# A change to a kernel

A Trainium2 kernel in raw Bass. Each change is traced through the code before it is run; then its result is given, and at the end why.

## The inputs

From the reference program:

~~~python
kernel_name = 'mk_decoder_preln_d2_seqx_r4_122df2'
~~~

The reference program's inputs, by name, type and shape:

~~~text
x: float32 [4, 512, 512]
fside_BxS2xS2_0: float32 [4, 512, 512]
ctx_1024: float32 [4, 512, 256]
fside_BxSx2_0: float32 [4, 512, 2]
L0_attn_conv_w: float32 [512, 1, 4]
L0_attn_conv_b: float32 [512]
L0_attn_xproj_w: float32 [160, 512]
L0_attn_dtproj_w: float32 [512, 128]
L0_attn_dtproj_b: float32 [512]
L0_attn_A_log: float32 [512, 16]
L0_attn_D_skip: float32 [512]
L0_ffn_W_router: float32 [512, 8]
L0_ffn_We_gate: float32 [8, 512, 352]
L0_ffn_We_up: float32 [8, 512, 352]
L0_ffn_We_down: float32 [8, 352, 512]
L0_ffn_Ws_gate: float32 [512, 704]
L0_ffn_Ws_up: float32 [512, 704]
L0_ffn_Ws_down: float32 [704, 512]
L1_attn_Wq: float32 [512, 2048]
L1_attn_Wk: float32 [512, 2048]
L1_attn_Wv: float32 [512, 2048]
L1_attn_conv_q_w: float32 [2048, 4]
L1_attn_conv_q_b: float32 [2048]
L1_attn_conv_k_w: float32 [2048, 4]
L1_attn_conv_k_b: float32 [2048]
L1_attn_conv_v_w: float32 [2048, 4]
L1_attn_conv_v_b: float32 [2048]
L1_attn_Wfa: float32 [512, 128]
L1_attn_Wfb: float32 [128, 2048]
L1_attn_A_log: float32 [16]
L1_attn_dt_bias: float32 [2048]
L1_attn_Wb: float32 [512, 16]
L1_attn_Wga: float32 [512, 128]
L1_attn_Wgb: float32 [128, 2048]
L1_attn_o_norm_w: float32 [128]
L1_attn_Wo: float32 [2048, 512]
L1_xattn_Wq: float32 [512, 512]
L1_xattn_Wkv: float32 [256, 1024]
L1_xattn_Wout: float32 [512, 512]
L1_xattn_bout: float32 [512]
L1_ffn_w1: float32 [1408, 512]
L1_ffn_w2: float32 [1408, 512]
L1_ffn_w3: float32 [512, 1408]
~~~

## The kernel

This version passes the check below. Parts that the changes do not touch are left out, as marked.

~~~python
from contextlib import ExitStack
import concourse.bass as bass
from concourse import mybir
F32 = mybir.dt.float32
BF16 = mybir.dt.bfloat16
U32 = mybir.dt.uint32
U16 = mybir.dt.uint16
ALU = mybir.AluOpType
ACT = mybir.ActivationFunctionType
AX = mybir.AxisListType.X
P = 128
B, S, D = 4, 512, 512
T = B * S
NT = T // P
DT = D // P
# ... lines 16 to 22 left out
    def sb(self, name, shape, dt=F32):
        return self.enter_context(self.nc.sbuf_tensor(f"{self.phase}_{name}", shape, dt))
    def ps(self, name, shape, dt=F32):
        return self.enter_context(self.nc.psum_tensor(f"{self.phase}_{name}", shape, dt))
    def sem(self, name):
        return self.nc.alloc_semaphore(f"{self.phase}_{name}")
# ... lines 29 to 136 left out
STATE, RANK, TAPS = 16, 128, 4
def selective_scan_layer(nc, g):
    with Scope(nc, "scan") as outer:
        hT = outer.sb("hT", [P, DT, T])
# ... lines 141 to 195 left out
            w_loaded = sc.sem("w_loaded")
# ... lines 197 to 283 left out
            steps = sc.sb("steps", [P, S])
# ... lines 285 to 355 left out
                        last = dve.tensor_scalar(d_diag[:, k, :], g["ident"][:], d_skip[:, k:k + 1], None, ALU.mult)
# ... lines 357 to 363 left out
                        def add(k):
                            xs = g["x"][:, bass.ds(b * TPB, TPB), k * P:(k + 1) * P]
                            dve.wait_ge(y_turned, b * DT + k + 1)
                            dve.tensor_tensor(xs, yT_ps[k % 2][:], xs, ALU.add).then_inc(y_added, 1)
# ... lines 368 to 387 left out
                        def turn(k):
                            i = b * DT + k
                            pe.wait_ge(y_copied, 2 + i + 1)
                            pe.wait_ge(y_added, i + 1)
                            for t in range(TPB):
                                last = pe.transpose(yT_ps[k % 2][:, t, :], y[:, k % 2, t * P:(t + 1) * P], g["ident"][:])
                            last.then_inc(y_turned, 1)
# ... lines 395 to 407 left out
def smooth_quant_layer(nc, g):
    with Scope(nc, "sq_h") as outer:
        hT = outer.sb("hT", [P, DT, T])
        layer_norm(nc, g, "sq", hT)
        KT = (DT, INNER // P)
# ... lines 413 to 424 left out
            qT = [sc.sb("xqT", [P, DT, S], BF16), sc.sb("wqT", [P, DT, S], BF16)]
# ... lines 426 to 428 left out
            silu = sc.sb("silu", [P, KT[1], S])
            up = sc.sb("up", [P, KT[1], S])
            actT = sc.sb("actT", [P, KT[1], S])
            back = sc.sb("back", [P, S])
# ... lines 433 to 435 left out
            w_loaded = sc.sem("w_loaded")
# ... lines 437 to 448 left out
            silu_done = sc.sem("silu_done")
# ... lines 450 to 597 left out
        hT = outer.sb("hT", [P, DT, T])
# ... lines 599 to 673 left out
            silu = sc.sb("silu", [P, 2, S])
# ... lines 675 to 680 left out
            silu_done = sc.sem("silu_done")
            act_done = sc.sem("act_done")
            out_done = sc.sem("out_done")
            out_added = sc.sem("out_added")
# ... lines 685 to 751 left out
                        def add(c):
                            for t in range(TPB):
                                i = c * TPB + t
                                dve.wait_ge(out_done, 2 * PER + (e * B + c) * TPB + t + 1)
                                dve.scalar_tensor_tensor(g["x"][:, i, :], out_ps[t][:], combine[:, i, bass.ds(e, 1)],
                                                         g["x"][:, i, :], ALU.mult, ALU.add).then_inc(out_added, 1)
# ... lines 758 to 763 left out
HEADS, K = 16, 128
L2_EPS, O_EPS = 1e-6, 1e-5
CHUNK = P
CHUNKS = S // CHUNK
HALVES = [1, 2, 4, 8, 16, 32, 64]
# ... lines 769 to 771 left out
        hT = outer.sb("hT", [P, DT, T])
        faT = outer.sb("faT", [P, T])
# ... lines 774 to 778 left out
def low_rank(nc, g, hT, faT, gaT, neg_a):
    with Scope(nc, "low") as sc:
# ... lines 781 to 783 left out
        beta = sc.sb("beta", [HEADS, T])
# ... lines 785 to 787 left out
        w_loaded = sc.sem("w_loaded")
# ... lines 789 to 794 left out
        with nc.Block() as block:
# ... lines 796 to 825 left out
            def _(dve):
                dve.wait_ge(a_exp, 1)
                dve.tensor_scalar(neg_a[:], neg_a[:], -1.0, None, ALU.mult)
                for c in range(B):
                    dve.wait_ge(f_done, c + 1)
                    dve.tensor_copy(faT[:, c * S:(c + 1) * S], f_ps[c % 2][:]).then_inc(copied, 1)
                    dve.tensor_copy(gaT[:, c * S:(c + 1) * S], g_ps[c % 2][:]).then_inc(copied, 1)
def delta_heads(nc, g, hT, faT, gaT, neg_a):
    NL = len(HALVES)
    PAD = TAPS - 1
    N = HEADS * B
    with Scope(nc, "delta_rule") as sc:
# ... lines 838 to 841 left out
        head_params = sc.sb("head_params", [P, 8])
        o_norm = sc.sb("o_norm", [P, 1])
        eps = sc.sb("eps", [P, 3])
        w_qkv = [sc.sb(f"w{i}", [P, DT, K]) for i in range(3)]
# ... lines 846 to 852 stand in the diff
        raw = [sc.sb(f"raw{i}", [P, PAD + S]) for i in range(3)]
        qkv = [[sc.sb(f"qkv{i}_{j}", [P, S]) for i in range(3)] for j in range(2)]
        q_n, k_n, vb = zip(*qkv)
        square = [raw[0][:, PAD:PAD + S], raw[1][:, PAD:PAD + S]]
        inv_norm = [sc.sb(f"inv_norm{i}", [P, S]) for i in range(2)]
        kb = sc.sb("kb", [P, S])
# ... lines 859 to 868 left out
        v_rows = [sc.sb(f"v_rows{j}", [P, CHUNKS, K]) for j in range(2)]
        gate = [sc.sb(f"gate{j}", [P, S]) for j in range(2)]
        QT = [sc.sb(f"QT{j}", [P, CHUNKS, CHUNK]) for j in range(2)]
        L_small = [sc.sb(f"L_small{j}", [P, CHUNKS, CHUNK]) for j in range(2)]
        L_large = [sc.sb(f"L_large{j}", [P, CHUNKS, CHUNK]) for j in range(2)]
        kb_state = [sc.sb(f"kb_state{j}", [P, S]) for j in range(2)]
        q_state = [sc.sb(f"q_state{j}", [P, S]) for j in range(2)]
        k_rows = [sc.sb(f"k_rows{j}", [P, CHUNKS, K]) for j in range(2)]
# ... lines 877 to 884 stand in the diff
        o_square = sc.sb("o_square", [P, S])
        o_inv = o_square
        o_gated = sc.sb("o_gated", [P, S])
        proj_ps = [sc.ps(f"proj{i}", [P, CHUNKS, CHUNK]) for i in range(2)]
        level_ps = [sc.ps(f"level{i}", [P, CHUNKS, CHUNK]) for i in range(2)]
# ... lines 890 to 892 left out
        out_ps = [seq_ps[:].rearrange("p a b -> p (a b)"), o_ps[:]]
# ... lines 894 to 896 left out
        eps_made = sc.sem("eps_made")
# ... lines 898 to 908 stand in the diff
        u1_done = sc.sem("u1_done")
# ... lines 910 to 913 left out
        vb_done = sc.sem("vb_done")
        q_normed = sc.sem("q_normed")
        k_normed = sc.sem("k_normed")
# ... lines 917 to 921 left out
        level_read = sc.sem("level_read")
# ... lines 923 to 931 left out
        to_state = sc.sem("to_state")
# ... lines 933 to 936 left out
        o_ready = sc.sem("o_ready")
# ... lines 938 to 954 stand in the diff
                 (13, "WT", "W", None, COPY_A, 4, 5),
                 (15, "R", "WT", "L_large", COPY_A, 5, 5),
                 (15, "RT", "L_large", "WT", COPY_V, 5, 5),
                 (17, "W", "RT", "W", SUB, 6, 6),
# ... lines 959 to 968 left out
        def flat(ap):
            return ap[:].rearrange("p a b -> p (a b)")
# ... lines 971 to 974 left out
        def pipeline(engine, *stages):
            def step(h, b, of):
                for s in range(SLOTS):
                    for d in reversed(of):
                        stages[d](s, h + (b - d) // B, (b - d) % B)
            depth = len(stages)
            for b in range(B):
                step(0, b, [d for d in range(depth) if d <= b])
            with engine.Fori(1, HEADS) as h:
                for b in range(B):
                    step(h, b, range(depth))
            for b in range(depth - 1):
                step(HEADS, b, range(b + 1, depth))
# ... lines 988 to 994 stand in the diff
                for i, name in enumerate("qkv"):
                    w, bias = ((g["conv_q_w"], g["conv_q_b"]), (g["conv_k_w"], g["conv_k_b"]), (g["conv_v_w"], g["conv_v_b"]))[i]
                    sp.dma_start(conv_w[i][:], w.rearrange("(h p) j -> p h j", p=P)).then_inc(params_loaded, 16)
                    sp.dma_start(conv_b[i][:], bias).then_inc(params_loaded, 16)
                sp.dma_start(dt_bias[:], g["dt_bias"]).then_inc(params_loaded, 16)
# ... lines 1000 to 1014 stand in the diff
                            sp.dma_start(w_gb[:], g["kda_wgb"][:, bass.ds(h * K, K)]).then_inc(wg_loaded, 16)
                        elif b == 2:
                            if later:
                                sp.wait_ge(out_done, TPB * B * h)
                            sp.dma_start(w_o[:], g["kda_wo"][bass.ds(h * K, K), :]).then_inc(wo_loaded, 16)
                load_head(0, False)
                with sp.Fori(1, HEADS) as h:
                    load_head(h, True)
                sp.wait_ge(params_loaded, 16 * 8)
# ... lines 1024 to 1030 stand in the diff
                for j in range(2):
                    for buf in (QT[j], L_small[j], L_large[j]):
# ... lines 1033 to 1037 left out
                for i, s in enumerate(HALVES):
# ... lines 1039 to 1042 left out
                    pool.affine_select(out=m, in_=m, compare_op=ALU.is_ge, fill=0.0, base=s - 1,
                                       pattern=[[0, CHUNKS], [2 * s, CHUNK // (2 * s)], [0, s]], channel_multiplier=-1)
                pool.drain()
# ... lines 1046 to 1057 stand in the diff
                        i = (slot - LEVEL_SLOT) // 2
                        s = HALVES[i]
                        first = halves(suffix[:], s, 0)
                        if i > 0:
                            pool.wait_ge(suffix_done, NL * n + i)
                            if i == 1:
                                pool.wait_ge(k_normed, n + 1)
                            pool.wait_ge(level_done, (NL + 1) * n + i)
                            pool.tensor_tensor(halves(k_first[:, i % 2, :], s, 0), halves(k_n[p][:], s, 0), first,
                                               ALU.mult).then_inc(k_ready, 1)
                            pool.wait_ge(k_ready, (NL - 1) * n + i)
                            pool.wait_ge(prefix_done, NL * n + i)
# ... lines 1070 to 1073 left out
                        pool.tensor_tensor(first, first, whole_second, ALU.mult).then_inc(suffix_done, 1)
                    elif slot == STATE_SLOT:
                        pool.wait_ge(suffix_done, NL * (n + 1))
                        pool.wait_ge(proj_read, PROJ * n)
                        pool.tensor_tensor(k_state[:], k_n[p][:], suffix[:], ALU.mult).then_inc(k_state_done, 1)
                        pool.wait_ge(prefix_done, NL * (n + 1))
                        pool.tensor_tensor(kb_state[p][:], kb[:], prefix[:], ALU.mult)
# ... lines 1081 to 1089 stand in the diff
                act.wait_ge(masks_made, 1)
                act.wait_ge(eps_made, 1)
                act.wait_ge(act_params_made, 1)
                def front(slot, h, b):
                    n, p = h * B + b, b % 2
                    if slot == 0 and b == 0:
                        act.drain()
                        act.activation(head_params[:], act_params[:, h, :], ACT.Copy)
                        act.drain()
                    if slot == 0:
                        act.wait_ge(proj_done, PROJ * n + DECAY + 1)
# ... lines 1101 to 1121 stand in the diff
                        act.activation(inv_norm[0][:], flat(bank(Q_NORM, p)), ACT.Ln, bias=eps[:, 0:1],
# ... lines 1123 to 1137 stand in the diff
                            act.wait_ge(o_ready, n - 1)
                        act.activation(gate[p][:], flat(bank(GATE, p)), ACT.Sigmoid).then_inc(proj_read, 1)
                def middle(slot, h, b):
                    n, p = h * B + b, b % 2
# ... lines 1142 to 1147 stand in the diff
                            act.activation(inv[name][:], inv_ps[i % 2][:], ACT.Copy).then_inc(inv_copied, 1)
                def back(slot, h, b):
                    n = h * B + b
                    if slot < 3 * CHUNKS and slot % 3 == 1:
                        c = slot // 3
                        act.wait_ge(vd_done, CHUNKS * n + c + 1)
                        act.wait_ge(to_state, CHUNKS * n + c)
                        act.activation(vd[:], seq_ps[:, 1, :], ACT.Copy).then_inc(vd_copied, 1)
                    elif slot == SQUARE_SLOT:
# ... lines 1157 to 1166 stand in the diff
            @block.vector
            def _(dve):
# ... lines 1169 to 1178 left out
                def front(slot, h, b):
                    n, p = h * B + b, b % 2
                    def take(i):
# ... lines 1182 to 1187 left out
                        last.then_inc(level_read, 1)
# ... lines 1189 to 1194 left out
                    if slot == 0:
                        dve.wait_ge(proj_read, PROJ * n + DECAY + 1)
                        dve.scalar_tensor_tensor(az[:], z[:], -1.0, z[:], ALU.mult, ALU.max).then_inc(abs_done, 1)
                        dve.wait_ge(exp_done, n + 1)
# ... lines 1199 to 1227 stand in the diff
                        dve.wait_ge(q_normed, n + 1)
                        second_halves(0)
                    elif LEVEL_SLOT <= slot < LEVEL_SLOT + 2 * NL and (slot - LEVEL_SLOT) % 2 == 0:
                        i = (slot - LEVEL_SLOT) // 2
                        whole_first = halves(prefix[:], HALVES[i], 0)[:, :, HALVES[i] - 1:HALVES[i]].to_broadcast([P, S // (2 * HALVES[i]), HALVES[i]])
                        dve.wait_ge(suffix_done, NL * n + i + 1)
                        dve.wait_ge(level_done, (NL + 1) * n + i + 1)
                        if i == 0 and not first_steps(n):
                            dve.wait_ge(to_state, CHUNKS * (n - 1))
# ... lines 1237 to 1240 left out
                        if i == 0:
                            dve.copy_predicated(QT[p][:], diag_bits, level_ps[0][:]).then_inc(level_read, 1)
# ... lines 1243 to 1249 left out
                def middle(slot, h, b):
                    n, p = h * B + b, b % 2
                    for i, (at, name, left, right, by, _, _) in enumerate(steps):
                        if at == slot and by != COPY_A:
                            dve.wait_ge(inv_done, NS * n + i + 1)
                            if by == COPY_V:
                                dve.tensor_copy(inv[name][:], inv_ps[i % 2][:]).then_inc(inv_added, 1)
                            else:
                                dve.tensor_tensor(X[p][:], X[p][:], inv_ps[i % 2][:],
                                                  ALU.add if by == ADD else ALU.subtract).then_inc(inv_added, 1)
                def back(slot, h, b):
# ... lines 1261 to 1281 left out
                    elif slot > OUT_SLOT and (slot - OUT_SLOT) % 2 == 1 and slot < OUT_SLOT + 2 * TPB:
                        t = (slot - OUT_SLOT) // 2
                        xr = g["x"][:, b * TPB + t, :]
                        dve.wait_ge(out_done, TPB * n + t + 1)
                        dve.tensor_tensor(xr, xr, out_ps[t % 2], ALU.add).then_inc(out_added, 1)
                pipeline(dve, front, middle, back)
            @block.tensor
            def _(pe):
                pe.wait_ge(masks_made, 1)
                def free_bank(i, n, p):
                    before = PROJ * n + i - 1
                    if not (first_steps(n) and before <= 0):
                        pe.wait_ge(proj_read, before)
                    return bank(i, p)
# ... lines 1296 to 1312 stand in the diff
                    elif slot == GATE_SLOT:
# ... lines 1314 to 1324 stand in the diff
                        for c in range(CHUNKS):
                            at = slice(c * CHUNK, (c + 1) * CHUNK)
                            last = pe.matmul(level_ps[0][:, c, :], k_n[p][:, at], q_n[p][:, at], start=True, stop=True)
                        last.then_inc(level_done, 1)
                    if LEVEL_SLOT <= slot < LEVEL_SLOT + 2 * NL and (slot - LEVEL_SLOT) % 2 == 0:
                        i = (slot - LEVEL_SLOT) // 2
# ... lines 1331 to 1336 stand in the diff
                            last = pe.matmul(level_ps[(i + 1) % 2][:, c, :], left,
                                             qb_second[:, i % 2, c, :, :].rearrange("p j m -> p (j m)"), start=True, stop=True)
                        last.then_inc(level_done, 1)
                def middle(slot, h, b):
                    n, p = h * B + b, b % 2
                    if slot == 0:
                        pe.wait_ge(k_state_done, n + 1)
                        to = free_bank(K_ROWS, n, p)
# ... lines 1345 to 1350 stand in the diff
                                pe.wait_ge(state_ops_done, n + 1)
                                pe.wait_ge(level_read, (NL + 1) * (n + 1))
# ... lines 1353 to 1361 left out
                def back(slot, h, b):
# ... lines 1363 to 1396 left out
X_HEADS, X_DIM, CTX_DIM = 32, 16, 256
# ... lines 1398 to 1400 left out
PART_PAIRS = [(a, b) for a in range(PARTS) for b in range(PARTS) if a + b < 2 * PARTS - 2]
# ... lines 1402 to 1411 left out
            hT = inner.sb("hT", [P, DT, T])
# ... lines 1413 to 1460 left out
        wq = sc.sb("wq", [P, DT, D])
# ... lines 1462 to 1472 left out
        w_loaded = sc.sem("w_loaded")
# ... lines 1474 to 1476 left out
        v_copied = sc.sem("v_copied")
# ... lines 1478 to 1609 left out
    N = B * DT
# ... lines 1611 to 1622 left out
        out_ps = sc.ps("out_ps", [P, S])
# ... lines 1624 to 1640 left out
        def steps(engine, step):
            for j in range(H):
                step(0, j, j == 0, False)
            with engine.Fori(1, N - 1) as n:
                for j in range(H):
                    step(n, j, False, False)
            for j in range(H):
                step(N - 1, j, False, j == H - 1)
# ... lines 1649 to 1693 left out
                def turn(n, j, i):
                    m = n * H + j
                    pe.wait_ge(exp_done, TPB + TPB * (m + 1))
                    pe.wait_ge((even_copied, odd_copied)[i % 2], 2 * m + i // 2)
                    for q in range(TPB):
                        last = pe.transpose(turned[i % 2][:, q, :], probs[:, j % 2, q, i * P:(i + 1) * P], g["ident"][:])
                    last.then_inc(probs_turned, 1)
# ... lines 1701 to 1711 left out
                def step(n, j, first, last):
                    before = (n, j - 1) if j else (n - 1, H - 1)
                    if first:
                        score(n, j)
                    if not last:
                        score(*((n, j + 1) if j + 1 < H else (n + 1, 0)))
                    for i in range(TPB):
                        turn(n, j, i)
                        if i % 2 == 1 and not first:
                            weigh(*before, i - 1)
                            weigh(*before, i)
                    if last:
                        for i in range(TPB):
                            weigh(n, j, i)
# ... lines 1726 to 1735 left out
                def step(n, j, first, last):
                    m = n * H + j
                    if first:
                        for i in range(TPB):
                            maximum(n, j, i)
                    for i in range(TPB):
                        if not last:
                            maximum(*((n, j + 1) if j + 1 < H else (n + 1, 0)), i)
                        if i % 2 == 1:
                            dve.wait_ge(probs_turned, TPB * m + i + 1)
                            dve.tensor_copy(probsT[:, j % 2, i, :], turned[1][:].rearrange("p a b -> p (a b)")).then_inc(odd_copied, 1)
                    dve.tensor_copy(sums_flat[:, n, j, :], head_sums[:, j % 2, :]).then_inc(sums_copied, 1)
                    if j == 0 and not first:
                        copy_out(n - 1)
                    if last:
                        copy_out(n)
# ... lines 1752 to 1760 left out
                def step(n, j, first, last):
                    m = n * H + j
                    if first:
                        for i in range(TPB):
                            exponent(n, j, i)
                    for i in range(TPB):
                        if i % 2 == 0:
                            act.wait_ge(probs_turned, TPB * m + i + 1)
                            act.activation(probsT[:, j % 2, i, :], turned[0][:].rearrange("p a b -> p (a b)"),
                                           ACT.Copy).then_inc(even_copied, 1)
                        if not last:
                            exponent(*((n, j + 1) if j + 1 < H else (n + 1, 0)), i)
# ... lines 1773 to 1779 left out
        out_ps = [sc.ps(f"out{j}", [P, D]) for j in range(2)]
        w_loaded = sc.sem("w_loaded")
# ... lines 1782 to 1785 left out
        out_done = sc.sem("out_done")
        out_added = sc.sem("out_added")
# ... lines 1788 to 1845 left out
FFN = 1408
FT = FFN // P
FFN_CHUNKS = [(lo, min(S, FFN - lo)) for lo in range(0, FFN, S)]
FC = len(FFN_CHUNKS)
QFLOOR = 1e-5
def bitlinear_layer(nc, g):
    with Scope(nc, "ffn") as outer:
        h = outer.sb("h", [P, NT, D])
        wq = [outer.sb("w1q", [P, DT, FFN], BF16), outer.sb("w2q", [P, DT, FFN], BF16), outer.sb("w3q", [P, FT, D], BF16)]
        w_mean = outer.sb("w_mean", [P, 3])
        normalize_rows(nc, g, "ffn", h)
        with Scope(nc, "ternary") as sc:
# ... lines 1858 to 1860 left out
            inv = sc.sb("inv", [P, 3])
            total = [sc.ps(f"total{i}", [P, 1]) for i in range(3)]
            w_loaded = [sc.sem(f"w_loaded{i}") for i in range(3)]
# ... lines 1864 to 1899 left out
                        pe.matmul(total[i][:], g["ones"][:], part[:, i:i + 1], start=True, stop=True).then_inc(total_done, 1)
# ... lines 1901 to 1910 stand in the diff
            aq = sc.sb("aq", [P, FFN], BF16)
            aqT = sc.sb("aqT", [P, FT, P], BF16)
            xq_ps = sc.ps("xq_ps", [P, DT, P], BF16)
            gate_ps = [sc.ps(f"gate_ps{j}", [P, S]) for j in range(2)]
            up_ps = [sc.ps(f"up_ps{j}", [P, S]) for j in range(2)]
            aq_ps = sc.ps("aq_ps", [P, 2 * DT * 2, P], BF16)
            out_ps = sc.ps("out_ps", [P, D])
            xq_done = sc.sem("xq_done")
            xq_turned = sc.sem("xq_turned")
            xq_copied = sc.sem("xq_copied")
            hidden_done = sc.sem("hidden_done")
            silu_done = sc.sem("silu_done")
            act_done = sc.sem("act_done")
            aq_done = sc.sem("aq_done")
            aq_turned = sc.sem("aq_turned")
# ... lines 1926 to 2003 stand in the diff
    g = {name.removeprefix("in_"): nc.dram_tensor(name, a.shape, mybir.dt.from_np(a.dtype), kind="ExternalInput").ap()
# ... lines 2005 to 2008 left out
    g["beta_dram"] = nc.dram_tensor("beta_dram", (HEADS, T), F32).ap()
# ... lines 2010 to 2012 left out
        g["ident"] = sc.sb("ident", [P, P])
# ... lines 2014 to 2081 left out
~~~

## The check

Each version is built for the chip and then run in the instruction-level simulator with its race detector on. The run must end, and the outputs must be finite and agree with the reference within bounds. A version can fail by a data race, a semaphore race, a deadlock, NaN or inf, wrong values, a read of memory that it has not written, or a refusal by the build. The simulator fills memory that was never written with NaN and refuses most reads of bytes that still belong to an earlier tile.

## Change 1, to the kernel above

~~~diff
--- before.py
+++ after.py
@@ -846,7 +846,7 @@
         w_fb = sc.sb("w_fb", [P, K])
         w_gb = sc.sb("w_gb", [P, K])
         w_o = sc.sb("w_o", [P, D])
-        beta = sc.sb("beta", [P, S])
+        beta = [sc.sb(f"beta{j}", [P, S]) for j in range(2)]
         level_mask = sc.sb("level_mask", [P, NL, S // 2], BF16)
         diag_mask = g["ident"][:].unsqueeze(1).to_broadcast([P, CHUNKS, P])
         diag_bits = g["ident"][:].bitcast(U32).unsqueeze(1).to_broadcast([P, CHUNKS, P])
@@ -877,8 +877,8 @@
         decay_end = [sc.sb(f"decay_end{j}", [P, CHUNKS]) for j in range(2)]
         X = [sc.sb(f"X{j}", [P, CHUNKS, CHUNK]) for j in range(2)]
         inv = {name: sc.sb(name, [P, CHUNKS, CHUNK]) for name in
-               ("LT", "L2", "L2T", "L4", "L4T", "L8T", "WT", "R", "RT", "R2", "R2T")}
-        inv["R4T"] = inv["LT"]
+               ("LT", "L2", "L2T", "L4", "L4T", "L8T", "WT")}
+        inv.update(R=inv["L2"], RT=inv["L2T"], R2=inv["L4"], R2T=inv["L4T"], R4T=inv["LT"])
         state = sc.sb("state", [P, 2, K])
         rhs = sc.sb("rhs", [P, K])
         vd = sc.sb("vd", [P, K])
@@ -898,11 +898,15 @@
         w_loaded = sc.sem("w_loaded")
         wg_loaded = sc.sem("wg_loaded")
         wo_loaded = sc.sem("wo_loaded")
-        beta_loaded = sc.sem("beta_loaded")
+        beta_loaded = [sc.sem(f"beta_loaded{j}") for j in range(2)]
         proj_done = sc.sem("proj_done")
         proj_read = sc.sem("proj_read")
         conv_done = sc.sem("conv_done")
+        conv_v_done = sc.sem("conv_v_done")
         silu_done = sc.sem("silu_done")
+        silu_v_done = sc.sem("silu_v_done")
+        v_turned = sc.sem("v_turned")
+        v_copied = sc.sem("v_copied")
         squared = sc.sem("squared")
         abs_done = sc.sem("abs_done")
         exp_done = sc.sem("exp_done")
@@ -938,17 +942,17 @@
         out_done = sc.sem("out_done")
         out_added = sc.sem("out_added")
         SLOTS = 27
-        NORMS, SCALE, QB_SLOT, LEVEL_SLOT, GATE_SLOT, STATE_SLOT = 7, 8, 11, 12, 18, 26
-        SQUARE_SLOT, NORM_SLOT, LN_SLOT, EXP_SLOT, GATED_SLOT, OUT_SLOT = 12, 13, 14, 16, 17, 18
-        DECAY, V, Q, KEY, Q_NORM, K_NORM, V_ROWS, GATE, K_ROWS, PROJ = range(10)
-        ORDER = (2, 0, 1)
+        QB_SLOT, LEVEL_SLOT, GATE_SLOT, STATE_SLOT = 11, 12, 19, 26
+        V_SLOT = 9
+        SQUARE_SLOT, NORM_SLOT, INV_SLOT, GATED_SLOT, OUT_SLOT = 12, 13, 14, 16, 18
+        DECAY, Q, KEY, V, Q_NORM, K_NORM, GATE, K_ROWS, PROJ = range(9)
         COPY_A, COPY_V, ADD, SUB = "scalar copies", "vector copies", "vector adds", "vector subtracts"
-        steps = [(1, "LT", "L_small", None, COPY_A, 0, 0),
-                 (3, "L2", "LT", "L_small", COPY_A, 1, 0),
-                 (3, "L2T", "L_small", "LT", COPY_V, 1, 0),
-                 (6, "W", "L2T", "W", ADD, 2, 1),
-                 (6, "L4", "L2T", "L2", COPY_A, 2, 1),
-                 (6, "L4T", "L2", "L2T", COPY_V, 2, 2),
+        steps = [(2, "LT", "L_small", None, COPY_A, 0, 0),
+                 (4, "L2", "LT", "L_small", COPY_A, 1, 0),
+                 (4, "L2T", "L_small", "LT", COPY_V, 1, 0),
+                 (7, "W", "L2T", "W", ADD, 2, 1),
+                 (7, "L4", "L2T", "L2", COPY_A, 2, 1),
+                 (7, "L4T", "L2", "L2T", COPY_V, 2, 2),
                  (8, "W", "L4T", "W", ADD, 3, 3),
                  (8, "L8T", "L4", "L4T", COPY_A, 3, 3),
                  (10, "W", "L8T", "W", ADD, 4, 4),
@@ -988,7 +992,7 @@
         def first_steps(n):
             return isinstance(n, int) and n < 2
         def bank(i, p):
-            return proj_ps[(i + p) % 2]
+            return proj_ps[(i + p * PROJ) % 2]
         with nc.Block() as block:
             @block.sync
             def _(sp):
@@ -1000,15 +1004,15 @@
                 sp.dma_start(o_norm[:], g["o_norm_w"]).then_inc(params_loaded, 16)
                 def load_head(h, later):
                     if later:
-                        sp.wait_ge(proj_done, PROJ * (B * h - 1) + KEY + 1)
+                        sp.wait_ge(proj_done, PROJ * (B * h - 1) + V + 1)
                     for w, to in ((g["kda_wq"], w_qkv[0]), (g["kda_wk"], w_qkv[1]), (g["kda_wv"], w_qkv[2])):
                         sp.dma_start(to[:], w.rearrange("(k p) n -> p k n", p=P)[:, :, bass.ds(h * K, K)]).then_inc(w_loaded, 16)
                     sp.dma_start(w_fb[:], g["kda_wfb"][:, bass.ds(h * K, K)]).then_inc(w_loaded, 16)
                     for b in range(B):
-                        if later or b > 0:
-                            sp.wait_ge(vb_done, h * B + b)
-                            sp.wait_ge(k_normed, h * B + b)
-                        sp.dma_start(beta[:], g["beta_dram"][bass.ds(h, 1), b * S:(b + 1) * S].to_broadcast([P, S])).then_inc(beta_loaded, 16)
+                        if later or b > 1:
+                            sp.wait_ge(vb_done, h * B + b - 1)
+                            sp.wait_ge(k_normed, h * B + b - 1)
+                        sp.dma_start(beta[b % 2][:], g["beta_dram"][bass.ds(h, 1), b * S:(b + 1) * S].to_broadcast([P, S])).then_inc(beta_loaded[b % 2], 16)
                         if b == 0:
                             if later:
                                 sp.wait_ge(proj_done, PROJ * (B * h - 1) + GATE + 1)
@@ -1024,7 +1028,8 @@
                 sp.wait_ge(w_loaded, 64 * HEADS)
                 sp.wait_ge(wg_loaded, 16 * HEADS)
                 sp.wait_ge(wo_loaded, 16 * HEADS)
-                sp.wait_ge(beta_loaded, 16 * N)
+                for j in range(2):
+                    sp.wait_ge(beta_loaded[j], 16 * N // 2)
             @block.gpsimd
             def _(pool):
                 pool.memset(level_mask[:], 1.0)
@@ -1046,12 +1051,10 @@
                 pool.nop().then_inc(masks_made, 1)
                 def front(slot, h, b):
                     n, p = h * B + b, b % 2
-                    if slot == 3:
-                        pool.wait_ge(silu_done, 3 * n + 1)
-                        pool.wait_ge(beta_loaded, 16 * (n + 1))
-                        pool.tensor_tensor(vb[p][:], vb[p][:], beta[:], ALU.mult).then_inc(vb_done, 1)
+                    if slot == 4:
+                        pool.drain()
                         pool.memset(suffix[:], 1.0)
-                    elif slot == SCALE:
+                    elif slot == 7:
                         pool.wait_ge(inv_norm_done, 2 * n + 2)
                         pool.tensor_tensor(q_n[p][:], q_n[p][:], inv_norm[0][:], ALU.mult).then_inc(q_normed, 1)
                     elif LEVEL_SLOT <= slot < LEVEL_SLOT + 2 * NL and (slot - LEVEL_SLOT) % 2 == 0:
@@ -1081,9 +1084,15 @@
                         pool.tensor_tensor(q_state[p][:], q_n[p][:], prefix[:], ALU.mult)
                         pool.wait_ge(level_read, (NL + 1) * n + HALVES.index(SMALL))
                         pool.tensor_tensor(X[p][:], diag_mask, L_small[p][:], ALU.subtract).then_inc(state_ops_done, 1)
-                def nothing(slot, h, b):
+                def middle(slot, h, b):
+                    n, p = h * B + b, b % 2
+                    if slot == 4:
+                        pool.wait_ge(silu_v_done, n + 1)
+                        pool.wait_ge(beta_loaded[p], 16 * (h * (B // 2) + b // 2 + 1))
+                        pool.tensor_tensor(vb[p][:], vb[p][:], beta[p][:], ALU.mult).then_inc(vb_done, 1)
+                def back(slot, h, b):
                     pass
-                pipeline(pool, front, nothing, nothing)
+                pipeline(pool, front, middle, back)
             @block.scalar
             def _(act):
                 act.wait_ge(params_loaded, 16 * 8)
@@ -1101,21 +1110,19 @@
                         act.activation(z[:], flat(bank(DECAY, p)), ACT.Identity, bias=head_params[:, 6:7]).then_inc(proj_read, 1)
                         act.wait_ge(abs_done, n + 1)
                         act.activation(e[:], az[:], ACT.Exp, scale=-1.0).then_inc(exp_done, 1)
-                    if slot in (1, 3, 5):
-                        i, use = ORDER[slot // 2], V + slot // 2
-                        act.wait_ge(proj_done, PROJ * n + use + 1)
-                        act.activation(raw[i][:, PAD:PAD + S], flat(bank(use, p)), ACT.Copy)
-                        act.activation(qkv[p][i][:], flat(bank(use, p)), ACT.Identity, bias=head_params[:, i:i + 1],
+                    if slot in (0, 1, 4):
+                        i = min(slot, 2)
+                        act.wait_ge(proj_done, PROJ * n + Q + i + 1)
+                        act.activation(raw[i][:, PAD:PAD + S], flat(bank(Q + i, p)), ACT.Copy)
+                        act.activation(qkv[p][i][:], flat(bank(Q + i, p)), ACT.Identity, bias=head_params[:, i:i + 1],
                                        scale=head_params[:, 3 + i:4 + i]).then_inc(proj_read, 1)
-                    if slot in (2, 4, 6):
-                        turn = slot // 2
-                        i = ORDER[turn - 1]
-                        act.wait_ge(conv_done, 3 * n + turn)
+                    if slot in (1, 3):
+                        i = slot // 2
+                        act.wait_ge(conv_done, 2 * n + i + 1)
                         act.activation(qkv[p][i][:], qkv[p][i][:], ACT.Silu).then_inc(silu_done, 1)
-                        if turn > 1:
-                            act.wait_ge(silu_done, 3 * n + turn)
-                            act.activation(square[i], qkv[p][i][:], ACT.Square).then_inc(squared, 1)
-                    elif slot == NORMS:
+                        act.wait_ge(silu_done, 2 * n + i + 1)
+                        act.activation(square[i], qkv[p][i][:], ACT.Square).then_inc(squared, 1)
+                    elif slot == 5:
                         act.wait_ge(u1_done, n + 1)
                         act.activation(lnu[:], u1[:], ACT.Ln).then_inc(ln_done, 1)
                         act.wait_ge(proj_done, PROJ * n + Q_NORM + 1)
@@ -1123,15 +1130,13 @@
                                        scale=float(K)).then_inc(proj_read, 1)
                         act.wait_ge(proj_done, PROJ * n + K_NORM + 1)
                         act.activation(inv_norm[1][:], flat(bank(K_NORM, p)), ACT.Ln, bias=eps[:, 1:2]).then_inc(proj_read, 1)
-                    elif slot == SCALE:
+                    elif slot == 6:
                         act.wait_ge(proj_read, PROJ * n + K_NORM + 1)
                         for i in (1, 0):
                             act.activation(inv_norm[i][:], inv_norm[i][:], ACT.Exp, scale=-0.5).then_inc(inv_norm_done, 1)
+                    elif slot == 7:
                         act.wait_ge(softplus_done, n + 1)
                         act.activation(prefix[:], lnu[:], ACT.Exp, scale=head_params[:, 7:8]).then_inc(decay_done, 1)
-                    elif slot == LEVEL_SLOT:
-                        act.wait_ge(proj_done, PROJ * n + V_ROWS + 1)
-                        act.activation(v_rows[p][:], bank(V_ROWS, p)[:], ACT.Copy).then_inc(proj_read, 1)
                     elif slot == GATE_SLOT:
                         act.wait_ge(proj_done, PROJ * n + GATE + 1)
                         if not first_steps(n):
@@ -1142,6 +1147,14 @@
                     if slot == 0:
                         act.wait_ge(proj_done, PROJ * n + K_ROWS + 1)
                         act.activation(k_rows[p][:], bank(K_ROWS, p)[:], ACT.Copy).then_inc(proj_read, 1)
+                    elif slot == 2:
+                        act.wait_ge(conv_v_done, n + 1)
+                        act.activation(vb[p][:], vb[p][:], ACT.Silu).then_inc(silu_v_done, 1)
+                    elif slot == V_SLOT:
+                        if not first_steps(n):
+                            act.wait_ge(to_state, CHUNKS * (n - 1))
+                        act.wait_ge(v_turned, n + 1)
+                        act.activation(v_rows[p][:], level_ps[1][:], ACT.Copy).then_inc(v_copied, 1)
                     for i, (at, name, left, right, by, _, _) in enumerate(steps):
                         if at == slot and by == COPY_A:
                             act.wait_ge(inv_done, NS * n + i + 1)
@@ -1157,10 +1170,9 @@
                         act.wait_ge(to_state, CHUNKS * (n + 1))
                         act.wait_ge(o_ready, n)
                         act.activation(o_square[:], o_ps[:], ACT.Square).then_inc(o_squared, 1)
-                    elif slot == LN_SLOT:
+                    elif slot == INV_SLOT:
                         act.wait_ge(o_norm_done, n + 1)
                         act.activation(o_inv[:], flat(seq_ps), ACT.Ln, bias=eps[:, 2:3], scale=1.0 / K)
-                    elif slot == EXP_SLOT:
                         act.drain()
                         act.activation(o_inv[:], o_inv[:], ACT.Exp, scale=-0.5).then_inc(o_inv_done, 1)
                 pipeline(act, front, middle, back)
@@ -1199,29 +1211,29 @@
                         dve.tensor_scalar(u1[:], e[:], 1.0, None, ALU.add).then_inc(u1_done, 1)
                         dve.drain()
                         dve.scalar_tensor_tensor(e[:], u1[:], 1.0, e[:], ALU.subtract, ALU.subtract)
-                    elif slot in (1, 3, 5):
-                        i = ORDER[slot // 2]
-                        dve.wait_ge(proj_read, PROJ * n + V + slot // 2 + 1)
+                    elif slot in (1, 2, 5):
+                        i = min(slot - 1, 2)
+                        dve.wait_ge(proj_read, PROJ * n + Q + i + 1)
                         for back_by in range(1, TAPS):
                             last = dve.scalar_tensor_tensor(qkv[p][i][:], raw[i][:, PAD - back_by:PAD - back_by + S],
                                                             conv_w[i][:, h, PAD - back_by:PAD - back_by + 1], qkv[p][i][:],
                                                             ALU.mult, ALU.add)
                             if back_by < TAPS - 1:
                                 dve.drain()
-                        last.then_inc(conv_done, 1)
-                    elif slot == NORMS:
+                        last.then_inc(conv_v_done if i == 2 else conv_done, 1)
+                    elif slot == 6:
                         dve.wait_ge(ln_done, n + 1)
                         dve.scalar_tensor_tensor(lnu[:], u1[:], 1.0, lnu[:], ALU.is_gt, ALU.mult)
                         dve.drain()
                         dve.tensor_tensor(lnu[:], lnu[:], e[:], ALU.subtract)
                         dve.drain()
                         dve.scalar_tensor_tensor(lnu[:], z[:], 0.0, lnu[:], ALU.max, ALU.add).then_inc(softplus_done, 1)
-                    elif slot == SCALE:
+                    elif slot == 7:
                         dve.wait_ge(inv_norm_done, 2 * n + 1)
                         dve.tensor_tensor(k_n[p][:], k_n[p][:], inv_norm[1][:], ALU.mult)
                         dve.drain()
-                        dve.wait_ge(beta_loaded, 16 * (n + 1))
-                        dve.tensor_tensor(kb[:], k_n[p][:], beta[:], ALU.mult).then_inc(k_normed, 1)
+                        dve.wait_ge(beta_loaded[p], 16 * (h * (B // 2) + b // 2 + 1))
+                        dve.tensor_tensor(kb[:], k_n[p][:], beta[p][:], ALU.mult).then_inc(k_normed, 1)
                     elif slot == QB_SLOT:
                         dve.drain()
                         dve.wait_ge(decay_done, n + 1)
@@ -1296,17 +1308,16 @@
                 def front(slot, h, b):
                     n, p = h * B + b, b % 2
                     tokens = slice(b * S, (b + 1) * S)
-                    if slot == 0:
-                        pe.wait_ge(w_loaded, 64 * (h + 1))
-                        pe.matmul(flat(free_bank(DECAY, n, p)), w_fb[:], faT[:, tokens], start=True, stop=True).then_inc(proj_done, 1)
-                    if slot < 6:
-                        turn, half = divmod(slot, 2)
-                        to = flat(free_bank(V + turn, n, p) if half == 0 else bank(V + turn, p))
-                        for k in range(half * DT // 2, (half + 1) * DT // 2):
-                            last = pe.matmul(to, w_qkv[ORDER[turn]][:, k, :], hT[:, k, tokens], start=(k == 0), stop=(k == DT - 1))
-                        if half == 1:
-                            last.then_inc(proj_done, 1)
-                    elif slot == NORMS:
+                    if slot in (0, 1, 2):
+                        if slot == 0:
+                            pe.wait_ge(w_loaded, 64 * (h + 1))
+                            pe.matmul(flat(free_bank(DECAY, n, p)), w_fb[:], faT[:, tokens], start=True, stop=True).then_inc(proj_done, 1)
+                        i = slot
+                        to = flat(free_bank(Q + i, n, p))
+                        for k in range(DT):
+                            last = pe.matmul(to, w_qkv[i][:, k, :], hT[:, k, tokens], start=(k == 0), stop=(k == DT - 1))
+                        last.then_inc(proj_done, 1)
+                    elif slot == 4:
                         for i in range(2):
                             pe.wait_ge(squared, 2 * n + i + 1)
                             pe.matmul(flat(free_bank(Q_NORM + i, n, p)), g["ones"][:], square[i], start=True, stop=True).then_inc(proj_done, 1)
@@ -1314,11 +1325,6 @@
                         pe.wait_ge(wg_loaded, 16 * (h + 1))
                         pe.matmul(flat(free_bank(GATE, n, p)), w_gb[:], gaT[:, tokens], start=True, stop=True).then_inc(proj_done, 1)
                     if slot == LEVEL_SLOT:
-                        pe.wait_ge(vb_done, n + 1)
-                        to = free_bank(V_ROWS, n, p)
-                        for c in range(CHUNKS):
-                            last = pe.transpose(to[:, c, :], vb[p][:, c * CHUNK:(c + 1) * CHUNK], g["ident"][:])
-                        last.then_inc(proj_done, 1)
                         pe.wait_ge(q_normed, n + 1)
                         pe.wait_ge(k_normed, n + 1)
                         pe.wait_ge(level_read, (NL + 1) * n)
@@ -1331,6 +1337,8 @@
                         pe.wait_ge(qb_ready, NL * n + i + 1)
                         pe.wait_ge(k_ready, (NL - 1) * n + i)
                         pe.wait_ge(level_read, (NL + 1) * n + i)
+                        if i == 0:
+                            pe.wait_ge(v_copied, n)
                         for c in range(CHUNKS):
                             at = slice(c * CHUNK, (c + 1) * CHUNK)
                             left = k_n[p][:, at] if i == 0 else k_first[:, i % 2, at]
@@ -1345,6 +1353,12 @@
                         for c in range(CHUNKS):
                             last = pe.transpose(to[:, c, :], k_state[:, c * CHUNK:(c + 1) * CHUNK], g["ident"][:])
                         last.then_inc(proj_done, 1)
+                    elif slot == V_SLOT:
+                        pe.wait_ge(vb_done, n + 1)
+                        pe.wait_ge(level_read, (NL + 1) * (n + 1))
+                        for c in range(CHUNKS):
+                            last = pe.transpose(level_ps[1][:, c, :], vb[p][:, c * CHUNK:(c + 1) * CHUNK], g["ident"][:])
+                        last.then_inc(v_turned, 1)
                     for i, (at, name, left, right, by, copied, added) in enumerate(steps):
                         if at == slot:
                             if i == 0:
@@ -1901,10 +1915,10 @@
         with Scope(nc, "ternary_ffn") as sc:
             x_max = sc.sb("x_max", [P, 2])
             x_inv = sc.sb("x_inv", [P, 2])
-            scales = sc.sb("scales", [P, 3])
+            scales = sc.sb("scales", [P, 2, 3])
             rounded = sc.sb("rounded", [P, D])
             xq = sc.sb("xq", [P, D], BF16)
-            xqT = sc.sb("xqT", [P, DT, P], BF16)
+            xqT = sc.sb("xqT", [P, 2, DT, P], BF16)
             silu = sc.sb("silu", [P, 2, S])
             act_rows = sc.sb("act_rows", [P, FFN])
             act_rounded = sc.sb("act_rounded", [P, FFN])
@@ -1926,78 +1940,124 @@
             aq_copied = sc.sem("aq_copied")
             out_done = sc.sem("out_done")
             out_added = sc.sem("out_added")
+            def steps(engine, step):
+                step(0, 0, True, False)
+                with engine.Fori(0, (NT - 2) // 2) as pair:
+                    for j in range(2):
+                        step(2 * pair + 1 + j, (1 + j) % 2, False, False)
+                step(NT - 1, (NT - 1) % 2, False, True)
+            def buffer(p, c):
+                return (p * FC + c) % 2
             with nc.Block() as block:
                 @block.sync
                 def _(sp):
                     sp.sem_inc(act_done, 2)
+                    sp.sem_inc(out_added, 1)
                 @block.vector
                 def _(dve):
-                    with dve.Fori(0, NT) as t:
+                    def quantize(t, p):
                         dve.tensor_reduce(x_max[:, 0:1], h[:, t, :], AX, ALU.max, apply_absolute_value=True)
                         dve.drain()
                         dve.tensor_scalar(x_max[:, 0:1], x_max[:, 0:1], QFLOOR, 1.0 / QMAX, ALU.max, ALU.mult)
                         dve.drain()
                         dve.reciprocal(x_inv[:, 0:1], x_max[:, 0:1])
-                        dve.tensor_scalar(scales[:, 0:2], w_mean[:, 0:2], x_max[:, 0:1], None, ALU.mult)
+                        dve.tensor_scalar(scales[:, p, 0:2], w_mean[:, 0:2], x_max[:, 0:1], None, ALU.mult)
                         dve.drain()
                         dve.tensor_scalar(rounded[:], h[:, t, :], x_inv[:, 0:1], ROUND, ALU.mult, ALU.add)
                         dve.drain()
+                        dve.wait_ge(xq_turned, t)
                         dve.tensor_scalar(xq[:], rounded[:], ROUND, None, ALU.subtract).then_inc(xq_done, 1)
+                    def activate(t, p):
                         for c, (lo, n) in enumerate(FFN_CHUNKS):
+                            j = buffer(p, c)
                             dve.wait_ge(silu_done, t * FC + c + 1)
-                            dve.scalar_tensor_tensor(act_rows[:, lo:lo + n], up_ps[c % 2][:, 0:n], scales[:, 1:2],
-                                                     silu[:, c % 2, 0:n], ALU.mult, ALU.mult).then_inc(act_done, 1)
-                            dve.drain()
+                            dve.scalar_tensor_tensor(act_rows[:, lo:lo + n], up_ps[j][:, 0:n], scales[:, p, 1:2],
+                                                     silu[:, j, 0:n], ALU.mult, ALU.mult).then_inc(act_done, 1)
+                        dve.drain()
                         dve.tensor_reduce(x_max[:, 1:2], act_rows[:], AX, ALU.max, apply_absolute_value=True)
                         dve.drain()
                         dve.tensor_scalar(x_max[:, 1:2], x_max[:, 1:2], QFLOOR, 1.0 / QMAX, ALU.max, ALU.mult)
                         dve.drain()
                         dve.reciprocal(x_inv[:, 1:2], x_max[:, 1:2])
-                        dve.tensor_scalar(scales[:, 2:3], w_mean[:, 2:3], x_max[:, 1:2], None, ALU.mult)
+                        dve.tensor_scalar(scales[:, p, 2:3], w_mean[:, 2:3], x_max[:, 1:2], None, ALU.mult)
                         dve.drain()
                         dve.tensor_scalar(act_rounded[:], act_rows[:], x_inv[:, 1:2], ROUND, ALU.mult, ALU.add)
                         dve.drain()
+                        dve.wait_ge(aq_turned, t)
                         dve.tensor_scalar(aq[:], act_rounded[:], ROUND, None, ALU.subtract).then_inc(aq_done, 1)
+                    def add(t, p):
                         dve.wait_ge(out_done, t + 1)
-                        dve.scalar_tensor_tensor(g["x"][:, t, :], out_ps[:], scales[:, 2:3], g["x"][:, t, :],
+                        dve.scalar_tensor_tensor(g["x"][:, t, :], out_ps[:], scales[:, p, 2:3], g["x"][:, t, :],
                                                  ALU.mult, ALU.add).then_inc(out_added, 1)
                         dve.drain()
+                    def step(t, p, first, last):
+                        if first:
+                            quantize(t, p)
+                        if not last:
+                            quantize(t + 1, 1 - p)
+                        activate(t, p)
+                        if not first:
+                            add(t - 1, 1 - p)
+                        if last:
+                            add(t, p)
+                    steps(dve, step)
                 @block.tensor
                 def _(pe):
-                    with pe.Fori(0, NT) as t:
+                    def turn(t):
                         pe.wait_ge(xq_done, t + 1)
+                        pe.wait_ge(xq_copied, t)
                         for k in range(DT):
                             last = pe.transpose(xq_ps[:, k, :], xq[:, k * P:(k + 1) * P], g["ident16"][:])
                         last.then_inc(xq_turned, 1)
+                    def out(t):
+                        pe.wait_ge(aq_copied, t + 1)
+                        pe.wait_ge(out_added, t + 1)
+                        for k in range(FT):
+                            last = pe.matmul(out_ps[:], aqT[:, k, :], wq[2][:, k, :], start=(k == 0), stop=(k == FT - 1))
+                        last.then_inc(out_done, 1)
+                    def step(t, p, first, last_step):
+                        if first:
+                            turn(t)
                         pe.wait_ge(xq_copied, t + 1)
                         for c, (lo, n) in enumerate(FFN_CHUNKS):
                             pe.wait_ge(act_done, t * FC + c + 1)
                             for i, to in ((0, gate_ps), (1, up_ps)):
                                 for k in range(DT):
-                                    last = pe.matmul(to[(c) % 2][:, 0:n], xqT[:, k, :], wq[i][:, k, lo:lo + n],
+                                    last = pe.matmul(to[buffer(p, c)][:, 0:n], xqT[:, p, k, :], wq[i][:, k, lo:lo + n],
                                                      start=(k == 0), stop=(k == DT - 1))
                             last.then_inc(hidden_done, 1)
+                        if not last_step:
+                            turn(t + 1)
+                        if not first:
+                            out(t - 1)
                         pe.wait_ge(aq_done, t + 1)
+                        pe.wait_ge(aq_copied, t)
                         for k in range(FT):
                             last = pe.transpose(aq_ps[:, k, :], aq[:, k * P:(k + 1) * P], g["ident16"][:])
                         last.then_inc(aq_turned, 1)
-                        pe.wait_ge(aq_copied, t + 1)
-                        pe.wait_ge(out_added, t)
-                        for k in range(FT):
-                            last = pe.matmul(out_ps[:], aqT[:, k, :], wq[2][:, k, :], start=(k == 0), stop=(k == FT - 1))
-                        last.then_inc(out_done, 1)
+                        if last_step:
+                            out(t)
+                    steps(pe, step)
                 @block.scalar
                 def _(act):
-                    with act.Fori(0, NT) as t:
+                    def copy(t, p):
                         act.wait_ge(xq_turned, t + 1)
-                        act.activation(xqT[:], xq_ps[:], ACT.Copy).then_inc(xq_copied, 1)
+                        act.activation(xqT[:, p, :, :], xq_ps[:], ACT.Copy).then_inc(xq_copied, 1)
+                    def step(t, p, first, last):
+                        if first:
+                            copy(t, p)
                         for c, (lo, n) in enumerate(FFN_CHUNKS):
+                            j = buffer(p, c)
                             act.wait_ge(hidden_done, t * FC + c + 1)
                             act.wait_ge(act_done, t * FC + c + 1)
-                            act.activation(silu[:, c % 2, 0:n], gate_ps[c % 2][:, 0:n], ACT.Silu,
-                                           scale=scales[:, 0:1]).then_inc(silu_done, 1)
+                            act.activation(silu[:, j, 0:n], gate_ps[j][:, 0:n], ACT.Silu,
+                                           scale=scales[:, p, 0:1]).then_inc(silu_done, 1)
+                        if not last:
+                            copy(t + 1, 1 - p)
                         act.wait_ge(aq_turned, t + 1)
+                        act.wait_ge(out_done, t)
                         act.activation(aqT[:], aq_ps[:, 0:FT, :], ACT.Copy).then_inc(aq_copied, 1)
+                    steps(act, step)
 PHASES = [selective_scan_layer, smooth_quant_layer, expert_layer, delta_rule_layer, cross_attention_layer,
           bitlinear_layer]
 def program(nc, arrays, phases):
~~~

### Trace

1. Inventory, in diff order.
 - `beta` becomes two buffers; `R, RT, R2, R2T` alias `L2, L2T, L4, L4T`.
 - `beta_loaded` is split by parity; `conv_v_done`, `silu_v_done`, `v_turned`, `v_copied` are new.
 - Slots move; PROJ goes 9 to 8 because V_ROWS leaves the projection banks; `bank` uses `p * PROJ`.
 - SP: weight and beta waits. Pool: `vb` multiply moves to middle slot 4, q scale to slot 7.
 - ACT: projections at 0, 1, 4; Silu at 1, 3; norms at 5, 6; prefix at 7; V Silu at middle 2; `v_rows` at middle 9; merged Ln/Exp.
 - DVE: conv at 1, 2, 5; softplus at 6; k at 7.
 - PE: projections at 0 to 2, norms at 4, V transpose at middle 9 into `level_ps[1]`.
 - FFN: `scales` and `xqT` doubled, loops software-pipelined.

2. Projection banks. With PROJ = 8 the bank is i % 2. PE order is DECAY 0, Q 1, KEY 2, V 3, Q_NORM 4, K_NORM 5, GATE 6, K_ROWS 7. ACT increments `proj_read` in that order: slot 0 twice, 1, 4, 5 twice, 19, next step's middle 0. `before = PROJ * n + i - 1` means use i-2 has been read. For n=0 KEY waits 1 and V waits 2; for n=5 DECAY waits 39, which is GATE of n=4. The banks are safe.

3. Can the front slots deadlock? ACT slot 0 reads Q; DVE 1 convolves q; ACT 1 copies KEY, then waits `conv_done` 2n+1. DVE 2 waits KEY; ACT 3 waits 2n+2. PE 4 needs `squared` 2n+2 (ACT 3) and, for K_NORM, 8n+4 (ACT 4, fed by PE 2). ACT 5 needs PE 4; DVE 6 needs `ln_done`; ACT 7 needs `softplus_done`; DVE 7 needs ACT 6. Every edge points backwards in slots, so there is no cycle.

4. Scratch reuse. `raw[2]` is rewritten by ACT at front 4 of n+1; ACT passed `conv_v_done, n+1` for n at middle 2 of that step. `square[0]` and `square[1]` are rewritten at slots 0 and 1 of the next step, after ACT waited for both norm matmuls. `z` and `e` are last read by DVE 6, and ACT passed `softplus_done`. `lnu` alternates under `ln_done` and `softplus_done`. `inv_norm[1]` is freed by DVE 7, before the DVE conv increment that ACT awaits.

5. Does the earlier prefix write (slot 7) hit Pool's slot 26 reads of the previous item? Pool then increments `state_ops_done`; PE waits for it before inverse step 0 at middle 2; ACT's LT copy waits `inv_done`. Slot 2 precedes 7, so the write is ordered. `kb`, written by DVE 7, is covered by DVE's L2T copy at middle 4. `q_n[p]`, rewritten two steps later, has the same chain behind it.

6. Beta. Item n overwrites item n-2. SP waits `vb_done` and `k_normed` >= n-1, so items 0..n-2 have finished. For h=0, b=2 both waits are 1. Reader thresholds `16 * (h * (B // 2) + b // 2 + 1)` give 16, 16, 32, 32, then 48; the final count is 512 each. A parity's next DMA starts only after both readers of its previous one, so one semaphore never counts two DMAs in flight. This meets the Trainium skill's DMA page, which says only the full multiple of 16 means the data landed.

7. Does SP block itself? At head h, b=2, the beta DMA is issued before waiting `out_done, TPB * B * h`. That work belongs to back(Bh-1), in step Bh+1, which needs no load of head h later than beta b=1, and the old `w_o`. Weights wait V of the last item, the last use of `w_qkv`; DECAY precedes it. No cycle.

8. V path. DVE front 5 leads to ACT middle 2, then Pool middle 4, then PE middle 9 and ACT middle 9. `vb[p]` is rewritten by ACT in step n+2, after ACT saw `v_turned`. Could `level_ps[1]` still be in use? PE waits `level_read, (NL + 1) * (n + 1)`, all 8 reads. The next front matmul there, i == 0, waits `v_copied, n` with its own n one larger: item 0 waits 0, item 1 waits 1. The bank is closed on both sides.

9. `v_rows[p]` is overwritten after `to_state, CHUNKS * (n - 1)`, so items through n-2 have left the state loop. Its reader lines are left out. PE back(n) follows the front(n+1) wait on `v_copied`. For the last item no front follows. There PE's step at slot 17 needs copied 6, whose sixth ACT copy is R at slot 15, later than slot 9 in ACT's order. The last item is ordered too.

10. Aliases. L2 and L2T are last read at slot 7; L4 and L4T at 8. R and RT arrive at 15 after an `inv_done` from a later PE matmul, and their inputs are WT and L_large. R2 and R2T follow R. The next item's L2 copy waits for PE work later than every R read. The bank counts at slot 7 still match: index 5 reuses index 3's bank, `added` 2. Live contents survive.

11. Pool at slot 4 drains before `memset(suffix)`; the last reader of `suffix` on printed lines is Pool itself. The GATE copy at 19 waits `o_ready, n - 1`; the gated product runs at 16. Merged Ln and Exp have a drain between them. SBUF for this layer falls by 6 KiB.

12. FFN indices. NT=16, FC=3. `steps` gives t=0, then 1..14 from 7 pairs, then 15; p is t % 2 each time. `(p * FC + c) % 2` equals (3t+c) % 2, so chunk k uses buffer k % 2. PE's `act_done` threshold k+1, less SP's 2, requires k-1 activations, freeing k-2. For k=0 the threshold is 1.

13. FFN progress. DVE: quantize 0, quantize 1 (`xq_turned` >= 1), activate 0. PE: turn 0, hidden 0, turn 1, transpose aq 0; next step hidden 1, turn 2, out 0, aq 1. For t=7: DVE quantizes 8, activates 7, adds 6; PE does hidden 7, turn 8, out 6, then aq 7. out(6) needs `out_added` 7: SP's 1 plus adds 0..5, finished in the prior step. Last: out(15) needs 16, and add(14) precedes add(15). No wait closes a circle.

14. FFN buffers. `xqT[1-p]` is copied after ACT saw all `hidden_done` of t, so PE finished t-1. `xq_ps` waits `xq_copied, t`; `aq_ps` waits `aq_copied, t`; `xq` and `aq` wait the turned counts; `aqT` waits `out_done, t`. Quantize writes only columns 0:2 of `scales[1-p]`, while add(t-1) reads column 2; ACT's read of column 0 for t-1 ended before `silu_done`. Is one drain after the chunk loop enough? Chunks write disjoint `act_rows` ranges, and the reduce follows the drain. `out_added` at t+1 cannot be met without SP's increment, since only t adds can precede out(t).

15. Legality. New operands are [P,1] slices, fp32 transposes into fp32 PSUM and bf16 transposes into bf16 PSUM. PSUM size is unchanged and FFN SBUF grows about 1 KiB. Dynamic indices such as `t + 1` are arithmetic on loop values, as `h * B + b` already is in waits. Five semaphores are added; the allocator lines are left out.

16. Weighing: no printed line yields a fault. The riskiest access is the V transpose into `level_ps[1]`, closed by `level_read, (NL + 1) * (n + 1)` before and `v_copied, n` after. What remains is unseen lines that depended on old slots. The forecast is a pass.

Verdict before the run: it passes the check (chance of passing: 84 in 100).

### Result

The version passed the check.

## Why change 1 passed

A near version failed with a semaphore race:

~~~text
SemaphoreRace: DVE (I-6597) waits for semaphore $122 delta_rule_beta_loaded >= 16, which can be met by SP (I-4896) (incremented it to 16) and also by SP (I-4898) (incremented it to 32): on hardware the wait may pass after either.
~~~

From that version to this one:

~~~diff
--- before.py
+++ after.py
@@ -899,5 +899,5 @@
         wg_loaded = sc.sem("wg_loaded")
         wo_loaded = sc.sem("wo_loaded")
-        beta_loaded = sc.sem("beta_loaded")
+        beta_loaded = [sc.sem(f"beta_loaded{j}") for j in range(2)]
         proj_done = sc.sem("proj_done")
         proj_read = sc.sem("proj_read")
@@ -1013,5 +1013,5 @@
                             sp.wait_ge(vb_done, h * B + b - 1)
                             sp.wait_ge(k_normed, h * B + b - 1)
-                        sp.dma_start(beta[b % 2][:], g["beta_dram"][bass.ds(h, 1), b * S:(b + 1) * S].to_broadcast([P, S])).then_inc(beta_loaded, 16)
+                        sp.dma_start(beta[b % 2][:], g["beta_dram"][bass.ds(h, 1), b * S:(b + 1) * S].to_broadcast([P, S])).then_inc(beta_loaded[b % 2], 16)
                         if b == 0:
                             if later:
@@ -1029,5 +1029,6 @@
                 sp.wait_ge(wg_loaded, 16 * HEADS)
                 sp.wait_ge(wo_loaded, 16 * HEADS)
-                sp.wait_ge(beta_loaded, 16 * N)
+                for j in range(2):
+                    sp.wait_ge(beta_loaded[j], 16 * N // 2)
             @block.gpsimd
             def _(pool):
@@ -1052,5 +1053,5 @@
                     n, p = h * B + b, b % 2
                     if slot == 4:
-                        pool.wait_ge(silu_done, 2 * n + 2)
+                        pool.drain()
                         pool.memset(suffix[:], 1.0)
                     elif slot == 7:
@@ -1088,5 +1089,5 @@
                     if slot == 4:
                         pool.wait_ge(silu_v_done, n + 1)
-                        pool.wait_ge(beta_loaded, 16 * (n + 1))
+                        pool.wait_ge(beta_loaded[p], 16 * (h * (B // 2) + b // 2 + 1))
                         pool.tensor_tensor(vb[p][:], vb[p][:], beta[p][:], ALU.mult).then_inc(vb_done, 1)
                 def back(slot, h, b):
@@ -1232,5 +1233,5 @@
                         dve.tensor_tensor(k_n[p][:], k_n[p][:], inv_norm[1][:], ALU.mult)
                         dve.drain()
-                        dve.wait_ge(beta_loaded, 16 * (n + 1))
+                        dve.wait_ge(beta_loaded[p], 16 * (h * (B // 2) + b // 2 + 1))
                         dve.tensor_tensor(kb[:], k_n[p][:], beta[p][:], ALU.mult).then_inc(k_normed, 1)
                     elif slot == QB_SLOT:
~~~

The easiest place to break was the beta prefetch. With two `beta` buffers, `if later or b > 1` lets SP issue items 0 and 1 with no wait between them.

In the near version both DMAs raised one `beta_loaded`. Its message names that pair: DVE's wait for 16 can be met by SP's increment to 16 or by the one to 32. The Trainium skill's DMA page gives the chip's reason: engines finish independently, so increments of the second DMA can fill the count before the first has landed.

The two versions also differ in Pool's front slot 4, where a wait on `silu_done` became `pool.drain()`; that line does not touch `beta_loaded` and has no part in the reported race.

Here `.then_inc(beta_loaded[b % 2], 16)` gives each parity its own semaphore. Items 0 and 1 raise different ones. Item 2 reuses parity 0 only after `vb_done` and `k_normed` reach 1, so both readers of item 0 have passed their waits. Readers ask `beta_loaded[p]` for `16 * (h * (B // 2) + b // 2 + 1)`: 16 for items 0 and 1, 32 for items 2 and 3, 48 for items 4 and 5. The last count is 16 * 64 // 2 = 512 per parity.

The kernel before change 1 was safe with one semaphore, because SP waited for both readers of every earlier item, so only one load was in flight.

The deciding rule, that a load which a wait does not count must be ordered after that wait or after the loads it counts, if it raises the same semaphore, rests on the message and the skill page.

The trace in hindsight. Step 6 decided it: "one semaphore never counts two DMAs in flight", with thresholds 16, 16, 32, 32, 48 and total 512, which recount correctly.

Step 3 is false in "Every edge points backwards in slots". ACT slot 1 waits for `conv_done` from DVE slot 1, and PE slot 4's K_NORM waits for ACT slot 4's read. These are same-slot edges; they close no cycle, since each awaited instruction depends only on earlier work.

Steps 9 and 11 rest partly on left-out readers of `v_rows` and the gate, and steps 9 and 10 on PE's left-out wait lines. The pass settles those doubts for the simulator's check only; the chip was not run.

To carry over. When a single buffer becomes two so that DMAs may overlap, check that each load either has its own semaphore or cannot fill a wait that does not count it, being ordered after that wait or after the loads the wait counts, and that the next load into a buffer waits for every compute reader of the previous one.
